# A change to a kernel

A Trainium2 kernel in raw Bass. Each change is traced through the code before it is run; then its result is given, and at the end why.

## The inputs

From the reference program:

~~~python
kernel_name = 'mk_seq_postln_d2_jaxref_r8_158de6'
~~~

The reference program's inputs, by name, type and shape:

~~~text
L0_attn_x: float32 [2, 1024, 128]
L0_attn_W_attn: float32 [128, 384]
L0_attn_b_attn: float32 [384]
L0_attn_W_proj: float32 [128, 128]
L0_attn_b_proj: float32 [128]
L0_attn_score_gain: float32 []
L0_ffn_gate_w: float32 [16, 128]
L0_ffn_Wg: float32 [16, 512, 128]
L0_ffn_Wu: float32 [16, 512, 128]
L0_ffn_Wd: float32 [16, 128, 512]
L0_ffn_Sg: float32 [256, 128]
L0_ffn_Su: float32 [256, 128]
L0_ffn_Sd: float32 [128, 256]
L1_attn_W_dq: float32 [128, 32]
L1_attn_W_uq: float32 [32, 128]
L1_attn_W_dkv: float32 [128, 32]
L1_attn_W_uk: float32 [32, 128]
L1_attn_W_uv: float32 [32, 128]
L1_attn_W_o: float32 [128, 128]
L1_ffn_Wg: float32 [128, 8]
L1_ffn_W1: float32 [8, 128, 256]
L1_ffn_W3: float32 [8, 128, 256]
L1_ffn_W2: float32 [8, 256, 128]
~~~

## The kernel

This version passes the check below. Parts that the changes do not touch are left out, as marked.

~~~python
from contextlib import ExitStack
import concourse.bass as bass
from concourse import mybir
F32 = mybir.dt.float32
BF16 = mybir.dt.bfloat16
F16 = mybir.dt.float16
I32 = mybir.dt.int32
U32 = mybir.dt.uint32
ALU = mybir.AluOpType
ACT = mybir.ActivationFunctionType
AX = mybir.AxisListType
P = 128
B = 2
T = 1024
# ... lines 15 to 17 left out
D = P // H
HQ = 4
NQ = B * H // HQ
BANK = 512
REP = 3
ROWS = REP * REP * D
# ... lines 24 to 33 left out
def cut(lo, hi, edges):
    out, at = [], lo
    while at < hi:
        nxt = min(hi, ((at - edges) // BANK + 1) * BANK + edges)
# ... lines 38 to 52 left out
def tail_groups():
    out = []
    for i in range(KT - 1):
        w = T - (i + 1) * P
        per, stride = (1, T) if w > BANK else (2, BANK) if w > BANK // 2 else (HQ, w)
# ... lines 58 to 89 left out
MROWS = ROWS + REP
NEG = -1e30
CH = B * T // BANK
CT = BANK // P
# ... lines 94 to 96 left out
MAX_JOBS = [((0, CT * 2, 2), [(0, 0, P), (4, BANK, P)]), ((1, CT * 2, 2), [(1, 0, 2 * P), (5, BANK, 2 * P)]),
            ((2, 1, 1), [(2, 0, 3 * P)]), ((10, 1, 1), [(6, BANK, 3 * P)]), ((3, 1, 1), [(3, 0, BANK)]),
            ((4, 1, 1), [(4, 0, BANK)]), ((5, 1, 1), [(5, 0, BANK)]), ((6, 1, 1), [(6, 0, BANK)]),
            ((7, 1, 1), [(7, 0, BANK)]), ((11, 1, 1), [(7, BANK, BANK)])]
# ... lines 101 to 113 left out
def build(nc, a, out):
    with ExitStack() as whole:
# ... lines 116 to 130 left out
        banks = [t[:, h * BANK:(h + 1) * BANK] for t in (causal_ps[0], causal_ps[1], tail_ps, acc_ps)
# ... lines 132 to 145 left out
        YT = sb("YT", [P, 2, BANK], F32)
# ... lines 147 to 208 left out
        first_full = sem("first_full")
# ... lines 210 to 222 left out
        act_s = sb("act_s", [P, 2, BANK], F32, M)
        hid_s = sb("hid_s", [P, IS // P, BANK], F32, M)
        S = sb("S", [P, NT, E0], F32, M)
# ... lines 226 to 271 left out
        N = ExitStack()
        latent = sb("latent", [2 * DC, B * T], F32, N)
        QM = sb("QM", [P, 2, HQ, T], BF16, N)
        KM = sb("KM", [P, 2, HQ, T], BF16, N)
# ... lines 276 to 304 left out
        act_f = sb("act_f", [P, 2, BANK], F32, F)
        hid_f = sb("hid_f", [P, 2, F1 // P, BANK], F32, F)
# ... lines 307 to 408 left out
        def _(sp):
# ... lines 410 to 430 left out
            def load_stack(q_stack, k_stack, g, done):
# ... lines 432 to 434 left out
                sp.dma_start(q_stack[0:ROWS, :, :].rearrange("p h t -> p (h t)"),
                             q.rearrange("d r x -> (d r) x").unsqueeze(1).broadcast_to([D * REP, REP, HQ * T])
                             ).then_inc(done, 16)
                for n in range(REP):
                    sp.dma_start(k_stack[n:ROWS:REP, :, :].rearrange("p h t -> p (h t)"),
# ... lines 440 to 472 left out
            for n in range(CH):
                sp.wait_ge(sh_sum, n + 1)
                sp.dma_start(moe_rows[0][n * BANK:(n + 1) * BANK, :].rearrange("(i p) d -> p i d", p=P),
# ... lines 476 to 486 left out
            for n in range(CH):
                for z, rows in zip((Z, Z_odd), moe_rows):
                    sp.dma_start(z[:, n * CT:(n + 1) * CT, :],
                                 rows[n * BANK:(n + 1) * BANK, :].rearrange("(i p) d -> p i d", p=P)).then_inc(z_in[n], 16)
            def load_max(g, par):
                load_stack(QM[:, par, :, :], KM[:, par, :, :], g, max_in[par])
# ... lines 493 to 495 left out
            def load_exp(g, par):
                sp.wait_ge(m_out, 16 * (g + 1))
                load_stack(QE[:, par, :, :], KE[:, par, :, :], g, exp_in[par])
                sp.dma_start(QE[ROWS:MROWS, par, :, :].rearrange("r h t -> r (h t)"), one_of_rows(m_rows, g)
# ... lines 500 to 532 left out
            for n in range(CH):
                sp.wait_ge(ln_x, 3 * CH + n + 1)
                sp.dma_start(out[n * BANK:(n + 1) * BANK, :].rearrange("(i p) d -> p i d", p=P),
# ... lines 536 to 538 left out
        def _(pe):
            pe.wait_ge(w_qk_in, 16)
            for m in range(2 * B):
# ... lines 542 to 545 left out
                for n in range(T // BANK):
                    mm = pe.matmul(causal_ps[m % 2][:, n * BANK:(n + 1) * BANK],
                                   w_attn[:, (m % 2) * P:(m % 2 + 1) * P],
                                   XT[:, b * T + n * BANK:b * T + (n + 1) * BANK], start=True, stop=True)
# ... lines 550 to 557 left out
            for b in range(B):
                pe.wait_ge(corr_ready, b + 1)
                for i in range(KT - 1):
                    mm = pe.matmul(acc_ps[:, b * BANK + i * H:b * BANK + (i + 1) * H],
# ... lines 562 to 573 left out
            def causal(slot, par, s, hh):
                for kt, c0, c1, q0 in score_cuts(s):
                    mm = pe.matmul(slot[:, c0:c1], KS[0:ROWS, par, hh, kt * P:(kt + 1) * P],
                                   QS[0:ROWS, par, hh, q0:q0 + c1 - c0], start=True, stop=True)
                return mm
            def tail(slot, par, s, n):
                i, h0, per, stride = TAIL[n]
                w = T - (i + 1) * P
                for hh in range(h0, h0 + per):
                    at = (hh - h0) * stride
                    for c0, c1 in cut(0, w, 0):
                        mm = pe.matmul(slot[:, at + c0:at + c1], QS[0:ROWS, par, hh, i * P:(i + 1) * P],
                                       KS[0:ROWS, par, hh, (i + 1) * P + c0:(i + 1) * P + c1], start=True, stop=True)
                return mm
            def sums(g, par, s, powered):
                rp, cuts = (par + s) % 2, value_cuts(s)
                def group(k):
# ... lines 591 to 603 left out
                    for hh in range(HQ):
                        src, w = (R4, VS[:, par, kt, hh * VW:(hh + 1) * VW]) if powered else (R1, sum_sel[:, :])
                        last = powered and kt == STEPS[-2 if qb <= BANK else -1][0]
# ... lines 607 to 644 left out
            def hold(n, bank):
                for _ in range(n):
                    pe.matmul(banks[bank], pt[:, 0, 0, 0:P], pt[:, 1, 0, 0:BANK], start=True, stop=True)
# ... lines 648 to 699 left out
            with pe.Fori(0, CH) as n:
                for k in range(IS // P):
                    total(3 * n + k)
                    for w, o in ((sg_t, 1), (su_t, 2)):
                        mm = pe.matmul(banks[o + 2 * k], w[:, k * P:(k + 1) * P], XT[:, bass.ds(n * BANK, BANK)],
# ... lines 705 to 801 left out
            for m in range(2 * B):
                b, r0 = m // 2, DC * (m % 2)
                if m % 2 == 0:
# ... lines 805 to 810 left out
                    for n in chunks:
                        pe.wait_ge(xt_sb, CH + n + 1)
                        pe.matmul(banks[4 + n][0:2 * DC, :], w_down[:, :], XT[:, n * BANK:(n + 1) * BANK],
# ... lines 814 to 817 left out
                for n in range(T // BANK):
                    mm = pe.matmul(causal_ps[m % 2][:, n * BANK:(n + 1) * BANK], w_up[r0:r0 + DC, 0, :],
                                   latent[r0:r0 + DC, b * T + n * BANK:b * T + (n + 1) * BANK], start=True, stop=True)
# ... lines 821 to 823 left out
                    for i in range(KT):
                        mm = pe.matmul(tail_ps[:, i * P:(i + 1) * P], latent[DC:2 * DC, b * T + i * P:b * T + (i + 1) * P],
                                       w_up[DC:2 * DC, 1, :], start=True, stop=True)
                    mm.then_inc(v_full, 1)
            pe.wait_ge(rest_done, 2 * REP * B + 2 * (REP - 1) * (B - 1) + 2)
            pe.wait_ge(v_sb, 2 * B)
            def row_scores(slot, par, n):
                hh, c = MAX[n]
                at = 0
                for i, k0, w in MAX_JOBS[c][1]:
                    diag = k0 + w == (i + 1) * P
                    mm = pe.matmul(slot[:, at:at + w], QM[0:ROWS, par, hh, i * P:(i + 1) * P],
                                   KM[0:ROWS, par, hh, k0:k0 + w], start=True, stop=not diag, skip_group_check=True)
                    if diag:
                        mm = pe.matmul(slot[:, at + w - P:at + w], mask[:, :], identb[:, :],
                                       start=False, stop=True, skip_group_check=True)
                    at += w
                return mm
            def max_job(g, par, n):
                at_least(pe, max_done, len(MAX) * (g - 2) + n - 1)
                if n < 2:
                    at_least(pe, m_sb, g)
                    at_least(pe, e_normed, g - 2)
                row_scores(tail_ps[:, n % 2 * BANK:(n % 2 + 1) * BANK], par, n).then_inc(max_full, 1)
            def first_job(g, i):
                i += len(MAX) * g
                at_least(pe, first_max, i - 5)
                row_scores(banks[i % 6], g, i % len(MAX)).then_inc(first_full, 1)
                if i == len(MAX) + FIRST_TURN - 1:
                    turn_max(0, acc_ps)
            def turn_max(g, slot=tail_ps):
                pe.wait_ge(mx_ready, g + 1)
                pe.transpose(slot[0:HQ * KT, 0:P], mxt[:, :, :], ident[:, :]).then_inc(mx_full, 1)
            def exp_scores(g, par, s, hh):
                cuts = score_cuts(s)
                def one(n):
                    kt, c0, c1, q0 = cuts[n]
                    if n == 0:
                        at_least(pe, exp_done, HQ * NS * g + HQ * s + hh - 1)
                    mm = pe.matmul(causal_ps[hh % 2][:, c0:c1], KE[0:MROWS, par, hh, kt * P:(kt + 1) * P],
                                   QE[0:MROWS, par, hh, q0:q0 + c1 - c0], start=True, stop=True)
                    if n == len(cuts) - 1:
                        mm.then_inc(exp_full, 1)
                return [(c1 - c0, lambda n=n: one(n)) for n, (_, c0, c1, _) in enumerate(cuts)]
            def exp_sums(g, par, s):
                rp, cuts = (par + s) % 2, value_cuts(s)
                def group(k):
                    kt, c0, qa, qb = cuts[k]
                    if k == 0:
                        pe.wait_ge(exp_masked, HQ * NS * g + HQ * (s + 1))
                        if s == 0:
                            at_least(pe, e_out, g)
                            pe.wait_ge(v_ready, NQ + g + 1)
                    for hh in range(HQ):
                        mm = pe.matmul(acc_ps[hh * VW:(hh + 1) * VW, qa:qb], VS[:, par, kt, hh * VW:(hh + 1) * VW],
                                       EX[:, rp, hh, c0:c0 + qb - qa], start=(kt == 0),
                                       stop=(kt == STEPS[-2 if qb <= BANK else -1][0]), tile_position=(0, hh * VW))
                    if k == len(cuts) - 1:
                        mm.then_inc(exp_summed, 1)
                return [(2 * (qb - qa), lambda k=k: group(k)) for k, (_, _, qa, qb) in enumerate(cuts)]
            def turn_exp(g):
                pe.wait_ge(e_out, g + 1)
                for i in range(KT):
                    mm = pe.transpose(tail_ps[:, i * P:(i + 1) * P], Esb[:, i * P:(i + 1) * P], ident[:, :])
                mm.then_inc(e_turned, 1)
            def run_all(jobs):
                for _, job in jobs:
                    job()
            def among(jobs, extra):
                out, done, passed, total = [], 0, 0, sum(w for w, _ in jobs)
                for w, job in jobs:
                    while done < len(extra) and passed + w / 2 >= total * (done + 0.5) / len(extra):
                        out.append(extra[done])
                        done += 1
                    out.append((w, job))
                    passed += w
                return out + extra[done:]
            def max_part(g, par, s):
                return [(0, lambda n=n: max_job(g, par, n)) for n in range(MAX_AT[s], MAX_AT[s + 1])]
            pe.wait_ge(masks_ready, 5)
# ... lines 904 to 909 stand in the diff
                if part == 0:
                    at_least(pe, e_normed, NQ - 2)
                    if n:
                        pe.wait_ge(yt_sb, CH + n)
                    turn_y(1, n, 4)
                else:
                    if n:
                        pe.wait_ge(z_sb, CH + n)
                    times_w(1, n, 5)
            def exp_quad(g, k, par, with_max, first=False, turn_maxima=True, beside=None):
                pe.wait_ge(exp_in[par], 16 * (STACK_DMAS + 1) * (k + 1))
                if with_max:
                    pe.wait_ge(max_in[par], 16 * STACK_DMAS * (k + 2))
                for hh in range(2):
                    run_all(exp_scores(g, par, 0, hh))
                if first:
                    turn_max(1, acc_ps)
                    pe.wait_ge(m_sb, 2)
                else:
                    if turn_maxima:
                        turn_max(g + 1)
                    run_all(exp_sums(g - 1, 1 - par, NS - 1))
                run_all(exp_scores(g, par, 0, 2))
                if not first:
                    pe.wait_ge(m_sb, g + 2 if turn_maxima else NQ)
                    at_least(pe, e_normed, g - 1)
                    if not turn_maxima:
                        pe.wait_ge(yt_sb, CH + CH // B)
                        pe.wait_ge(z_sb, CH + CH // B)
                    turn_exp(g - 1)
                run_all(exp_scores(g, par, 0, 3))
                for s in range(1, NS):
                    jobs = [cut for hh in range(HQ) for cut in exp_scores(g, par, s, hh)]
                    jobs = jobs[:2] + spread(jobs[2:], exp_sums(g, par, s - 1))
                    run_all(among(jobs, max_part(g + 2, par, s)) if with_max else
                            among(jobs, beside[s]) if beside else jobs)
            exp_quad(0, 0, 0, True, first=True)
            exp_quad(1, 0, 1, True)
            with pe.Fori(1, NQ // 2 - 1) as j:
                exp_quad(2 * j, j, 0, True)
                exp_quad(2 * j + 1, j, 1, True)
            exp_quad(NQ - 2, NQ // 2 - 1, 0, False, beside=[
                [], [], [(0, lambda: project_first(0, 0))],
                [(0, lambda: project_first(1, 0)), (0, lambda: project_first(0, 1))],
                [(0, lambda: project_first(1, 1))]])
            def turn_normed(n):
                pe.wait_ge(ln_x, 2 * CH + n + 1)
                for i in range(CT):
                    mm = pe.transpose(banks[XT2_BANK[n]][:, i * P:(i + 1) * P], X[:, n * CT + i, :], ident[:, :])
                mm.then_inc(xt_full, 1)
            def turn_first(n):
                pe.wait_ge(e_normed, NQ - 1)
                turn_normed(n)
            def route_half(b, bank):
                pe.wait_ge(xt_sb, 2 * CH + (b + 1) * CH // B)
                pe.wait_ge(f_gate_in, 16)
                for n in range(b * CH // B, (b + 1) * CH // B):
                    route(n, gate1, E1, f_logits, bank=bank, first=b * KT)
            exp_quad(NQ - 1, NQ // 2 - 1, 1, False, turn_maxima=False, beside=[
                [], [(0, lambda: turn_first(0))], [(0, lambda: turn_first(1))], [(0, lambda: route_half(0, 4))], []])
            KF = F1 // P
            def ffn_up(p, m):
                e, n = FFN[p]
                k = e % HALF_E
                if m == 0:
                    pe.wait_ge(f_win[k], 16 * 3 * (e // HALF_E + 1))
                if p:
                    pe.wait_ge(f_hid, KF * (p - 1) + m + 1)
                else:
                    pe.wait_ge(exp_done, HQ * NS * NQ - 1 + m)
                for w, o in ((w1, 0), (w3, 1)):
                    mm = pe.matmul(banks[2 * m + o], w[:, k, m * P:(m + 1) * P],
                                   XT[:, n * BANK:(n + 1) * BANK], start=True, stop=True)
                mm.then_inc(f_up, 1)
            def up(p):
                for m in range(KF):
                    ffn_up(p, m)
            def down(p):
                e, n = FFN[p]
                pe.wait_ge(f_hid, KF * (p + 1))
                if p >= 2:
# ... lines 991 to 1026 left out
        def _(act):
# ... lines 1028 to 1063 left out
            def evacuate(g, half):
# ... lines 1065 to 1067 left out
                cols = slice(half * BANK, (half + 1) * BANK)
# ... lines 1069 to 1105 left out
            def copy_xt(layer, n):
                act.wait_ge(xt_full, CH * layer + n + 1)
                bank = XT2_BANK[n] if layer == 2 else 4 + n
                act.activation(XT[:, n * BANK:(n + 1) * BANK], banks[bank], ACT.Copy).then_inc(xt_sb, 1)
# ... lines 1110 to 1140 left out
            def copy_latent(n):
                act.wait_ge(lat_full, n + 1)
                act.activation(latent[:, n * BANK:(n + 1) * BANK], banks[4 + n][0:2 * DC, :], ACT.Copy).then_inc(lat_sb, 1)
# ... lines 1144 to 1223 left out
        def _(dve):
# ... lines 1225 to 1265 left out
            def take_corr():
                dve.wait_ge(corr_full, B)
                for b in range(B):
                    ins = dve.tensor_copy(corr[:, b * (NQ // B):(b + 1) * (NQ // B), 0:KT - 1, :],
                                          acc_ps[:, b * BANK:b * BANK + (KT - 1) * H].rearrange(
# ... lines 1271 to 1526 left out
            def row_max_of(g, par, n):
                half = n % 2
                dve.wait_ge(max_full, len(MAX) * (g - 2) + n + 1)
                maxima(par, n, tail_ps[:, half * BANK:(half + 1) * BANK], dve.tensor_reduce, ALU.max, negate=True
# ... lines 1531 to 1589 left out
            for n in range(CH // B):
                dve.wait_ge(xt_full, 2 * CH + n + 1)
                dve.tensor_copy(XT[:, n * BANK:(n + 1) * BANK], banks[XT2_BANK[n]]).then_inc(xt_sb, 1)
# ... lines 1593 to 1891 left out
~~~

## The check

Each version is built for the chip and then run in the instruction-level simulator with its race detector on. The run must end, and the outputs must be finite and agree with the reference within bounds. A version can fail by a data race, a semaphore race, a deadlock, NaN or inf, wrong values, a read of memory that it has not written, or a refusal by the build. The simulator fills memory that was never written with NaN and refuses most reads of bytes that still belong to an earlier tile.

## Change 1, to the kernel above

~~~diff
--- before.py
+++ after.py
@@ -904,6 +904,8 @@
             for g in range(2):
                 pe.wait_ge(max_in[g], 16 * STACK_DMAS)
                 for i in range(len(MAX)):
+                    if g:
+                        pe.matmul(banks[7], QM[0:ROWS, g, 0, 0:P], KM[0:ROWS, g, 0, 0:BANK], start=True, stop=True)
                     first_job(g, i)
             pe.wait_ge(first_max, 2 * len(MAX))
             def project_first(n, part):
~~~

### Trace

1. There is one hunk, in the first-maxima loop. When g = 1, before each `first_job(1, i)`, PE issues an extra matmul into `banks[7]`. Stationary is `QM[0:ROWS, 1, 0, 0:P]` and moving is `KM[0:ROWS, 1, 0, 0:BANK]`, with start and stop set. It has no increment, no wait and no new buffer. The index i and the arguments of `first_job` are unchanged.

2. Which bank is `banks[7]`? The list runs over `(causal_ps[0], causal_ps[1], tail_ps, acc_ps)` with slices `h * BANK`. Line 132, which closes the comprehension, is left out. The uses fit two halves per tensor: `max_job` alternates halves of `tail_ps`, and `first_job` rotates over `banks[i % 6]`, while `turn_max(0, acc_ps)` stays outside that rotation. So banks 0-3 are causal, 4-5 tail and 6-7 acc. `banks[7]` is `acc_ps[:, 512:1024]`.

3. Legality: the output is 128 partitions by 512 fp32 columns, exactly one 2 KiB bank. Both operands are BF16 in SBUF, start at partition 0 and have ROWS partitions, the same forms `row_scores` uses: QM 128 columns, KM up to `BANK` wide. The last dimension is T = 1024, so 0:128 and 0:512 are inside. This closes.

4. Are the operand bytes present? The filler sits after `pe.wait_ge(max_in[g], 16 * STACK_DMAS)` with g = 1. `load_max` fills `QM[:, par]` and `KM[:, par]` through `load_stack` on `max_in[par]`. The Q DMA covers 0:ROWS for all four heads, and the K DMAs cover `n:ROWS:REP` for n = 0, 1, 2. `max_in[1]` at the full count means every row has landed. The operands are written.

5. Can a reload of parity 1 overwrite operands under a filler? The wait guarding that reload in SP is left out. The last filler precedes `first_job(1, len(MAX) - 1)`, which already reads parity 1 and increments `first_full` on completion. The Trainium skill states that matmuls start and complete in program order on PE, so anything gated on that job's completion also covers every filler. Filler reads extend no lifetime beyond that job.

6. Who could still be reading bank 7 from before? The down projection wrote `banks[4 + n]`, so n = 3 used bank 7, and ACT's `copy_latent(3)` read it into latent columns 1536:2048. For b = 1 the V projection reads `latent[DC:2 * DC, b * T + i * P:...]`, up to column 2048, which needs that copy. The exact `lat_sb` wait lies in omitted lines, but the data path requires it before the V matmuls. PE also passes `pe.wait_ge(v_sb, 2 * B)`, whose last value follows those V matmuls. The first filler is therefore behind the ACT read of bank 7. `take_corr` also read bank 7 (b = 1), but in the earlier layer, before the latent output rewrote that bank.

7. Does anything run on bank 7 beside the fillers? Trips: at g = 0 nothing is added. At g = 1, i = 0 the filler writes bank 7 and then job index `len(MAX)` writes a bank in 0..5. A middle trip reaches `i == len(MAX) + FIRST_TURN - 1`, where `turn_max(0, acc_ps)` writes `acc_ps[0:HQ*KT, 0:P]`, which is bank 6. Its consumer reads bank 6 while later fillers write bank 7. Does that collide? Collisions are counted per bank and quadrant, and these are different banks. The last trip's filler again touches only 7. The row-max readers use banks 0..5.

8. Could start=True on bank 7 clear an open accumulation group? The only open group nearby is the diagonal mask addition in `row_scores`, inside banks 0..5 and wholly within one call. The filler is issued before the call, never between the two matmuls. The zero region is one bank, so nothing is lost.

9. Does filler output survive into results? The next printed writes to bank 7 are `exp_sums(0, ...)` with `start=(kt == 0)` on `acc_ps[..., qa:qb]`. Each quadrant's first matmul there clears the bits and overwrites. `turn_max(1, acc_ps)` uses bank 6. PE writes stay in queue order, with first-group starts after all fillers. Stale scores are not added.

10. Semaphores: the filler increments nothing. `first_full`, `first_max`, `mx_full` and `max_full` keep their counts, and `at_least(pe, first_max, i - 5)` is unchanged. The filler waits on nothing, so no cycle forms.

11. Weighing: no fault is found. The riskiest new access is the first filler's write to bank 7 against `copy_latent(3)`. It closes through the V projection's dependence on latent and `pe.wait_ge(v_sb, 2 * B)`. The later use closes through `start=(kt == 0)`. The forecast is that the version passes, with extra PE work that keeps the array busy.

Verdict before the run: it passes the check (chance of passing: 94 in 100).

### Result

The version passed the check.

## Why change 1 passed

A near version failed with a data race:

~~~text
RaceCondition: Single-core race (core 0)
WRITE(QM) without proper synchronization with prior op READ(QM) which is PE instruction #2368, but this WRITE is only synchronized with PE instructions through #2367. The current op is SDMA packets on HWDGE queue of SP (qSPDynamicHW) engines 0,1,2,3,4,5,6,7,8,9,10,11 (#157 on engine 0).
Prior Instruction I-2767 :  PE Matmult out=[dt.float32@acc_ps_set+512:[[1024, 128], [1, 512]]] in=[dt.bfloat16@KM_set+4096:[[8192, 72], [1, 512]], dt.bfloat16@QM_set+4096:[[8192, 72], [1, 128]]] start_tensor_calc=True stop_tensor_calc=True tile_size=(128, 128) tile_position=(0, 0) 
[cut]
~~~

From that version to this one:

~~~diff
--- before.py
+++ after.py
@@ -905,7 +905,7 @@
                 pe.wait_ge(max_in[g], 16 * STACK_DMAS)
                 for i in range(len(MAX)):
-                    first_job(g, i)
                     if g:
                         pe.matmul(banks[7], QM[0:ROWS, g, 0, 0:P], KM[0:ROWS, g, 0, 0:BANK], start=True, stop=True)
+                    first_job(g, i)
             pe.wait_ge(first_max, 2 * len(MAX))
             def project_first(n, part):
~~~

The added matmul reads `QM[0:ROWS, g, 0, 0:P]` and carries no increment, so nothing can wait on it directly. SP later refills the same parity through `load_max`, whose guarding wait is left out. The refill is safe because each filler is issued before `first_job(g, i)`, and that job ends in `.then_inc(first_full, 1)`. The Trainium skill's TensorE page states that matmuls start and complete in program order, so a wait that covers the last job covers every filler too.

The near version swaps the two lines. The last filler then follows the last `first_job`, and no later increment covers it before the reload. Its message fits: the QM write is "only synchronized with PE instructions through #2367", while the read is #2368. The printed filler writes `acc_ps_set+512`, which is `banks[7]`, and reads `QM_set+4096`, which is parity 1 (HQ * T = 4 * 1024 = 4096). That #2367 is the last `first_job` matmul is likely, not named.

Bank 7 is otherwise idle here: the first jobs use `banks[i % 6]`, `turn_max(0, acc_ps)` writes the first bank of `acc_ps`, and `exp_sums` later restarts bank 7 with `start=(kt == 0)`.

On a chip. No chip run of this version is shown, and a pass in the simulator leaves that open.

The trace in hindsight. The forecast was right. Step 5 decided it: the last filler precedes the job whose completion releases parity 1, which is the order the near version reverses. Step 11 misranked the risk: it named the bank 7 write against `copy_latent(3)`, while the near run failed on the QM read that step 5 had closed. Step 2 inferred the bank map past a left-out line; the message's `acc_ps_set+512` confirms it for bank 7. Step 5 rested on a left-out SP wait; the near message shows the refill's cover ending one PE instruction short of the filler. Step 6 rested on left-out `lat_sb` and `v_sb` lines and did not mention `copy_xt`, which also reads bank 7 for n = 3. The pass settles those doubts for the simulator only.

To carry over. When a matmul without an increment is added to a PE loop, check that a later matmul, transpose or drain with an increment, one that the refill of its operands waits for, still follows it on the last trip. On PE, completion in program order then covers the added read.
